# A change to a kernel

A Trainium2 kernel in Tile for eight cores. Each change is traced through the code before it is run; then its result is given, and at the end why.

## The inputs

From the reference program:

~~~python
kernel_name = 'mk_xattn_ffn_d1_seqx_r4_b780c4'
~~~

The reference program's inputs, by name, type and shape, before any split over the cores:

~~~text
x: bfloat16 [1, 2048, 256]
ctx_1024: bfloat16 [1, 1601, 256]
L0_xattn_Wq: bfloat16 [256, 256]
L0_xattn_bq: bfloat16 [256]
L0_xattn_Wk: bfloat16 [256, 256]
L0_xattn_bk: bfloat16 [256]
L0_xattn_Wv: bfloat16 [256, 256]
L0_xattn_bv: bfloat16 [256]
L0_xattn_Wo: bfloat16 [256, 256]
L0_xattn_bo: bfloat16 [256]
L0_ffn_w1: bfloat16 [1024, 256]
L0_ffn_b1: bfloat16 [1024]
L0_ffn_w2: bfloat16 [256, 1024]
L0_ffn_b2: bfloat16 [256]
~~~

## The kernel

This version passes the check below.

~~~python
import concourse.bass as bass
from concourse import mybir
from concourse.kernels.custom_comms.operand import get_peer_info
from concourse.libnrt import PhysicalAddress, logical_to_physical_core_id
from concourse.masks import make_identity
A = mybir.ActivationFunctionType
O = mybir.AluOpType
X = mybir.AxisListType.X
f32 = mybir.dt.float32
bf = mybir.dt.bfloat16
i32 = mybir.dt.int32
f16 = mybir.dt.float16
PSUM = bass.MemoryType.PSUM
S = 1601
NB = 13
NCH = 32
LAST = S - 12 * 128
MAGIC = 1536.0
BIG = 2.0**80
EPS = 1e-5
FLOOR1 = 256e-5 * EPS
FLOOR2 = 1e-5 * EPS**0.5
GROUPS = [list(range(8))]
def input_shard_spec():
    ax = ("core_a", "core_b", "hbm")
    return {
        "x": (None, ax, None),
        "L0_ffn_w1": (ax, None),
        "L0_ffn_w2": (None, ax),
    }
def kernel(tc, ins, outs):
    nc = tc.nc
    x, ctx = ins["x"], ins["ctx_1024"]
    wq, wk, wv, wo = (ins["L0_xattn_W" + c] for c in "qkvo")
    bq, bv, bo = (ins["L0_xattn_b" + c] for c in "qvo")
    w1, b1, w2, b2 = (ins["L0_ffn_" + n] for n in ("w1", "b1", "w2", "b2"))
    out = outs[0]
    with tc.sbuf_pool(name="sb", bufs=1) as p:
        def T(shape, dt, name):
            return p.tile(shape, dt, name=name)
        xs = T([128, 2, 256], bf, "xs")
        nc.sync.dma_start(out=xs[:], in_=x[0].rearrange("(p t) d -> p t d", t=2))
        brow = T([1, 3, 256], bf, "brow")
        wq_s = T([128, 2, 256], bf, "wq_s")
        wk_s = T([128, 2, 256], bf, "wk_s")
        nc.sync.dma_start(out=wq_s[:], in_=wq[:, :].rearrange("(k p) d -> p k d", p=128))
        nc.sync.dma_start(out=wk_s[:], in_=wk[:, :].rearrange("(k p) d -> p k d", p=128))
        cx = T([128, NB, 256], bf, "cx")
        for c in range(3):
            nc.sync.dma_start(
                out=cx[:, 4 * c : 4 * c + 4, :],
                in_=ctx[0, 512 * c : 512 * c + 512, :].rearrange("(j p) d -> p j d", p=128),
            )
            if c == 0:
                nc.sync.dma_start(out=brow[:, 0, :], in_=bq[None, :])
        nc.sync.dma_start(out=cx[:LAST, 12, :], in_=ctx[0, 1536:S, :])
        w1s = T([128, 256], bf, "w1s")
        w2s = T([128, 2, 128], bf, "w2s")
        nc.sync.dma_start(out=w1s[:], in_=w1[:, :])
        nc.sync.dma_start(out=w2s[:], in_=w2[:, :].rearrange("(k p) f -> p k f", p=128))
        wo_s = T([128, 2, 256], bf, "wo_s")
        wv_s = T([128, 2, 256], bf, "wv_s")
        nc.sync.dma_start(out=wo_s[:], in_=wo[:, :].rearrange("(k p) d -> p k d", p=128))
        nc.sync.dma_start(out=wv_s[:], in_=wv[:, :].rearrange("(k p) d -> p k d", p=128))
        nc.sync.dma_start(out=brow[:, 1, :], in_=bv[None, :])
        nc.sync.dma_start(out=brow[:, 2, :], in_=bo[None, :])
        b1r = T([128, 1024], bf, "b1r")
        nc.sync.dma_start(out=b1r[:], in_=b1[None, :].to_broadcast([128, 1024]))
        b2b = T([128, 256], bf, "b2b")
        G = nc.gpsimd
        idb = T([128, 128], bf, "idb")
        make_identity(nc, idb[:])
        warm = T([128, 512], bf, "warm")
        nc.vector.addr_align(256, offset=206, max_nops=0)
        nc.vector.memset(warm[:], 0.0)
        tiny = T([128, 1], f32, "tiny")
        nc.scalar.activation(out=tiny[:], in_=warm[:, 0:1], func=A.Exp)
        mhalf = T([128, 2], f32, "mhalf")
        nc.vector.memset(mhalf[:], -0.5)
        magic = T([128, 1], f32, "magic")
        nc.vector.memset(magic[:], MAGIC)
        phalf = T([128, 1], f32, "phalf")
        nc.vector.memset(phalf[:], 0.5)
        mone = T([128, 1], f32, "mone")
        nc.vector.memset(mone[:], -1.0)
        nmagic = T([128, 1], f32, "nmagic")
        nc.vector.memset(nmagic[:], -MAGIC)
        onesb = T([128, 128], bf, "onesb")
        nc.vector.memset(onesb[:], 1.0)
        onesf = T([128, 128], f32, "onesf")
        nc.vector.memset(onesf[:], 1.0)
        idh = T([128, 128], f16, "idh")
        nbig = T([128, 128], bf, "nbig")
        ctxT = [T([128, 2, 512 if c < 3 else LAST], bf, f"ctxT{c}") for c in range(4)]
        xnT = [T([128, 2, 128], bf, f"xnT{t}") for t in range(2)]
        wqk = T([128, 2, 256], bf, "wqk")
        qb = T([128, 2], f32, "qb")
        qT = [T([128, 2, 128], bf, f"qT{t}") for t in range(2)]
        part = T([128, 2], f32, "part")
        junk = T([128, 256], f32, "junk")
        tot = T([128, 2], f32, "tot")
        totg = T([128, 8, 2], f32, "totg")
        wraw = T([128, 512], bf, "wraw")
        bcol = T([128, 4], bf, "bcol")
        woT = T([128, 2, 256], bf, "woT")
        wvo = T([128, 2, 256], bf, "wvo")
        bsum = T([128, 256], f32, "bsum")
        slot = T([128, 512], bf, "slot")
        every = T([128, 8, 512], bf, "every")
        xn = [T([128, 256], bf, f"xn{t}") for t in range(2)]
        rs = [T([128, 1], f32, f"rs{t}") for t in range(2)]
        mv = [T([128, 2], f32, f"mv{t}") for t in range(2)]
        P = [[T([128, 512 if c < 3 else LAST], bf, f"P{t}{c}") for c in range(4)] for t in range(2)]
        E = [T([128, 512 if c < 3 else LAST], f32, f"E{c}") for c in range(4)]
        MK = [T([128, 512 if c < 3 else LAST], bf, f"MK{c}") for c in range(4)]
        M8 = [T([128, 32], f32, f"M8{t}") for t in range(2)]
        NM = [T([128, 1], f32, f"NM{t}") for t in range(2)]
        FL = T([128, NCH], bf, "FL")
        FI = T([1, 4], i32, "FI")
        FX = T([128, 2], bf, "FX")
        cand = [T([128, NCH, 8], f32, f"cand{t}") for t in range(2)]
        cand2 = T([128, NCH * 8], f32, "cand2")
        rsum = [T([128, 4], f32, f"rsum{t}") for t in range(2)]
        res = [T([128, 7, 256], bf, f"res{t}") for t in range(2)]
        wk1 = T([128, S], f32, "wk1")
        wk2 = T([128, S], f32, "wk2")
        wkp = T([128, S], bf, "wkp")
        cnt = T([128, 1], f32, "cnt")
        pp_cm = tc.psum_pool(name="ps", bufs=1)
        pp = pp_cm.__enter__()
        def B(tag, shape, dt):
            return pp.tile(shape, dt, name="p" + tag, tag=tag, bufs=1)
        ENG = {mybir.EngineType.PE, mybir.EngineType.Activation, mybir.EngineType.DVE, mybir.EngineType.Pool}
        with tc.manual_schedule(engines=ENG):
            pwarm = B("x", [128, 512], f32)
            def dummy(n):
                for i in range(n):
                    nc.tensor.matmul(pwarm[:], warm[:, 0:128], warm[:], start=True, stop=True)
            def lnstat(t):
                st = T([128, 6], f32, f"st{t}")
                nc.vector.bn_stats(out=st[:], in_=xs[:, t, :])
                nc.vector.bn_aggr(out=mv[t][:], in_=st[:])
                nc.vector.tensor_scalar(out=rs[t][:], in0=mv[t][:, 1:2], scalar1=EPS, scalar2=None, op0=O.add)
                G.tensor_tensor(out=rs[t][:], in0=rs[t][:], in1=mhalf[:, 0:1], op=O.pow)
            pcs = {}
            def ctx_t(c, half=None):
                if half is None:
                    pc = B(("a2", "x", "b1", "x")[c], [128, 2, 512], bf)
                    js, off = range(4 if c < 3 else 1), 0
                else:
                    pc = B(("a2", "a1")[half], [128, 2, 256], bf)
                    js, off = range(2 * half, 2 * half + 2), 256 * half
                for j in js:
                    rows = 128 if c < 3 else LAST
                    for k in range(2):
                        nc.tensor.transpose(
                            pc[:, k, j * 128 - off : j * 128 - off + rows],
                            cx[:rows, 4 * c + j, k * 128 : (k + 1) * 128],
                            idb[:rows, :rows],
                        )
                pcs[c, half] = pc
            def ctx_e(c, eng, half=None):
                w = 512 if c < 3 else LAST
                pc = pcs[c, half]
                d = slice(0, w) if half is None else slice(256 * half, 256 * half + 256)
                src = pc[:, :, :w] if half is None else pc[:]
                if eng == "v":
                    nc.vector.tensor_copy(out=ctxT[c][:, :, d], in_=src)
                else:
                    nc.scalar.activation(out=ctxT[c][:, :, d], in_=src, func=A.Copy)
            def xn_(t):
                nc.vector.tensor_scalar(
                    out=xn[t][:], in0=xs[:, t, :], scalar1=mv[t][:, 0:1], scalar2=rs[t][:],
                    op0=O.subtract, op1=O.mult,
                )
            pxt, pqs = {}, {}
            def xn_t(t):
                pxt[t] = B("b2", [128, 2, 128], bf)
                for k in range(2):
                    nc.tensor.transpose(pxt[t][:, k, :], xn[t][:, k * 128 : (k + 1) * 128], idb[:])
            def proj(t):
                for j in range(2):
                    pq = pqs[t, j] = B(("b0", "r" if t == 0 else "x")[j], [128, 128], f32)
                    for k in range(2):
                        nc.tensor.matmul(
                            pq[:], wqk[:, k, j * 128 : (j + 1) * 128], xnT[t][:, k, :], start=k == 0, stop=k == 1
                        )
            def qt(t, engs):
                for j in range(2):
                    if engs[j] == "v":
                        nc.vector.tensor_scalar(
                            out=qT[t][:, j, :], in0=pqs[t, j][:], scalar1=1.0 / 16, scalar2=qb[:, j : j + 1],
                            op0=O.mult, op1=O.add,
                        )
                    else:
                        nc.scalar.activation(
                            out=qT[t][:, j, :], in_=pqs[t, j][:], func=A.Identity, scale=1.0 / 16,
                            bias=qb[:, j : j + 1],
                        )
            SC = [[None] * 4, [None] * 4]
            def score(t, c):
                w = 512 if c < 3 else LAST
                if c < 3:
                    tl = B("ab"[t] + str(c), [128, 512], f32)
                    SC[t][c] = tl[:, :]
                else:
                    SC[t][c] = R[:, 65 * t : 65 * t + 65]
                parts = [slice(0, 256), slice(256, 512)] if (t, c) == (0, 0) else [slice(0, w)]
                for i, d in enumerate(parts):
                    for k in range(2):
                        nc.tensor.matmul(
                            SC[t][c][:, d], qT[t][:, k, :], ctxT[c][:, k, d], start=k == 0 and i == 0, stop=k == 1,
                            skip_group_check=True,
                        )
            def scan_steps(t, c):
                n = 10 if c < 3 else 2
                w = 512 if c < 3 else LAST
                for i in range(n):
                    lo, hi = w * i // n, w * (i + 1) // n
                    nc.vector.max(out=cand[t][:, 10 * c + i, :], in_=SC[t][c][:, lo:hi])
                    yield
            def scan(t, c):
                for _ in scan_steps(t, c):
                    pass
            def top32(t):
                m8 = M8[t]
                src = cand[t][:].rearrange("p a b -> p (a b)")
                nc.vector.max(out=m8[:, 0:8], in_=src)
                yield
                for r in range(3):
                    nc.vector.match_replace(
                        out=cand2[:], in_to_replace=m8[:, 8 * r : 8 * r + 8], in_values=src, imm_value=-3.0e38
                    )
                    yield
                    src = cand2[:]
                    nc.vector.max(out=m8[:, 8 * r + 8 : 8 * r + 16], in_=src)
                    if r < 2:
                        yield
            def hidden(t):
                nc.vector.tensor_scalar(
                    out=FL[:], in0=cand[t][:, :, 7], scalar1=M8[t][:, 31:32], scalar2=None, op0=O.is_gt, op1=O.add,
                    accum_out=FX[:, t : t + 1],
                )
            dummy(4)
            dummy(2)
            lnstat(0)
            lnstat(1)
            G.tensor_scalar(out=nbig[:], in0=idb[:], scalar1=-BIG, scalar2=None, op0=O.mult)
            G.dma_start(out=b2b[:], in_=b2[None, :].to_broadcast([128, 256]))
            pw = B("r", [128, 2, 256], f32)
            for i in range(2):
                for o in range(2):
                    nc.tensor.matmul(
                        pw[:, i, :], wq_s[:, o, i * 128 : (i + 1) * 128], wk_s[:, o, :], start=o == 0, stop=o == 1
                    )
            nc.scalar.activation(out=wqk[:], in_=pw[:], func=A.Copy)
            xn_(0)
            pm = B("b1", [128, 512], f32)
            for i in range(2):
                nc.tensor.matmul(
                    pm[:, i : i + 1], brow[:, 0, i * 128 : (i + 1) * 128], onesb[0:1, 0:1], start=True, stop=True
                )
            nc.vector.tensor_copy(out=bcol[:, 0:2], in_=pm[:, 0:2])
            xn_t(0)
            nc.vector.tensor_copy(out=xnT[0][:], in_=pxt[0][:])
            for j in range(2):
                for o in range(2):
                    nc.tensor.matmul(
                        pm[:, 4 + j : 5 + j], wk_s[:, o, j * 128 : (j + 1) * 128], bcol[:, o : o + 1],
                        start=o == 0, stop=o == 1,
                    )
            nc.vector.tensor_scalar(out=qb[:], in0=pm[:, 4:6], scalar1=1.0 / 16, scalar2=None, op0=O.mult)
            ctx_t(0, 0)
            ctx_e(0, "v", 0)
            proj(0)
            ctx_t(0, 1)
            qt(0, "sv")
            ctx_e(0, "v", 1)
            xn_(1)
            ctx_t(1)
            ctx_e(1, "s")
            score(0, 0)
            ctx_t(2)
            xn_t(1)
            ctx_e(2, "s")
            scan(0, 0)
            score(0, 1)
            ctx_t(3)
            score(0, 2)
            nc.scalar.activation(out=xnT[1][:], in_=pxt[1][:], func=A.Copy)
            ctx_e(3, "s")
            proj(1)
            qt(1, "ss")
            R = B("r", [128, 512], f32)
            score(1, 3)
            score(0, 3)
            pt = B("x", [128, 512], bf)
            for k in range(2):
                nc.tensor.transpose(pt[:, k * 128 : k * 128 + 128], w1s[:, k * 128 : (k + 1) * 128], idb[:])
                nc.tensor.transpose(pt[:, 256 + k * 128 : 384 + k * 128], w2s[:, k, :], idb[:])
            nc.scalar.activation(out=junk[:], in_=w1s[:], func=A.Abs, accum_out=part[:, 0:1])
            nc.scalar.activation(out=junk[:], in_=w2s[:], func=A.Abs, accum_out=part[:, 1:2])
            nc.scalar.activation(out=wraw[:], in_=pt[:], func=A.Copy)
            scan(0, 1)
            scan(0, 2)
            scan(0, 3)
            scan_b = [scan_steps(1, c) for c in range(4)]
            next(scan_b[3])
            g_0 = top32(0)
            next(g_0)
            score(1, 0)
            pm = B("b2", [128, 512], f32)
            nc.tensor.matmul(pm[:, 0:2], onesf[:], part[:], start=True, stop=True)
            for i in range(2):
                nc.tensor.matmul(
                    pm[:, 2 + i : 3 + i], brow[:, 1, i * 128 : (i + 1) * 128], onesb[0:1, 0:1], start=True, stop=True
                )
            nc.scalar.activation(out=tot[:], in_=pm[:, 0:2], func=A.Copy)
            nc.scalar.activation(out=bcol[:, 2:4], in_=pm[:, 2:4], func=A.Copy)
            pt = B("x", [128, 2, 256], bf)
            for k in range(2):
                for c in range(2):
                    nc.tensor.transpose(
                        pt[:, k, c * 128 : c * 128 + 128], wo_s[:, c, k * 128 : (k + 1) * 128], idb[:]
                    )
            nc.scalar.activation(out=woT[:], in_=pt[:], func=A.Copy)
            nc.scalar.activation(out=NM[0][:], in_=M8[0][:, 0:1], func=A.Copy, scale=-1.0)
            score(1, 1)
            score(1, 2)
            pv = B("x", [128, 2, 256], f32)
            for k in range(2):
                for o in range(2):
                    nc.tensor.matmul(
                        pv[:, k, :], wv_s[:, o, k * 128 : (k + 1) * 128], woT[:, o, :], start=o == 0, stop=o == 1
                    )
            nc.scalar.activation(out=wvo[:], in_=pv[:], func=A.Copy)
            pb_ = R[:, 256:512]
            for o in range(2):
                nc.tensor.matmul(
                    pb_, bcol[:, 2 + o : 3 + o].to_broadcast([128, 128]), woT[:, o, :], start=False, stop=False,
                    skip_group_check=True,
                )
            nc.tensor.matmul(pb_, onesb[0:1, :], brow[:, 2, :], start=False, stop=True, skip_group_check=True)
            nc.scalar.activation(out=bsum[:], in_=pb_, func=A.Copy)
            def maskexp(t, cs):
                for c in cs:
                    nc.scalar.activation(out=MK[c][:], in_=SC[t][c], func=A.Relu, scale=-1.0, bias=M8[t][:, 31:32])
                    nc.tensor.matmul(SC[t][c], nbig[:], MK[c][:], start=False, stop=True, skip_group_check=True)
            def expsum(t, c):
                nc.scalar.activation(
                    out=P[t][c][:], in_=SC[t][c], func=A.Exp, bias=NM[t][:], accum_out=rsum[t][:, c : c + 1]
                )
            def keep_warm(n, bank="x"):
                pd = B(bank, [128, 512], f32)
                for i in range(n):
                    nc.tensor.matmul(pd[:], warm[:, 0:128], warm[:], start=True, stop=True)
            def one_scan():
                for g_ in scan_b:
                    try:
                        next(g_)
                        return True
                    except StopIteration:
                        pass
                return False
            def run(*gs):
                gs = list(gs)
                while gs:
                    for g_ in list(gs):
                        try:
                            next(g_)
                        except StopIteration:
                            gs.remove(g_)
            one_scan()
            for _ in g_0:
                one_scan()
            maskexp(0, range(4))
            while one_scan():
                pass
            Z = [[T([128, 1], f32, f"z{t}_{i}") for i in range(32)] for t in range(2)]
            def fill():
                hidden(0)
                yield
                nc.vector.tensor_copy(out=idh[:], in_=idb[:])
                yield
                nc.vector.tensor_reduce(out=Z[0][26][:], in_=rsum[0][:], axis=X, op=O.add)
                yield
                nc.vector.reciprocal(out=Z[0][27][:], in_=Z[0][26][:])
            def expe(c):
                nc.scalar.activation(out=E[c][:], in_=SC[1][c], func=A.Exp, bias=NM[1][:])
            g_t = top32(1)
            next(g_t)
            for c in range(4):
                expsum(0, c)
            nc.scalar.activation(out=NM[1][:], in_=M8[1][:, 0:1], func=A.Copy, scale=-1.0)
            run(g_t, fill())
            keep_warm(2)
            with tc.collective(replica_groups=GROUPS, shared_outs=[totg[:]], sems=1) as cc:
                inc = cc.remote_dma_broadcast_einops(totg[:], tot[:], remote_sem=cc.sems[0], repeat="R p f -> S p R f")
                cc.wait_inc(cc.sems[0], inc, acquire=[totg[:]])
            ws = T([128, 2], f32, "ws")
            ws4 = T([128, 4, 2], f32, "ws4")
            G.tensor_tensor(out=ws4[:], in0=totg[:, 0:4, :], in1=totg[:, 4:8, :], op=O.add)
            G.tensor_tensor(out=ws4[:, 0:2, :], in0=ws4[:, 0:2, :], in1=ws4[:, 2:4, :], op=O.add)
            G.tensor_tensor(out=ws[:], in0=ws4[:, 0, :], in1=ws4[:, 1, :], op=O.add)
            G.tensor_scalar(out=ws[:], in0=ws[:], scalar1=1.0 / 262144, scalar2=1e-5, op0=O.mult, op1=O.max)
            wsk = T([128, 1], f32, "wsk")
            G.tensor_scalar(out=wsk[:], in0=ws[:, 0:1], scalar1=1.0 / 256, scalar2=None, op0=O.mult)
            winv = T([128, 1], f32, "winv")
            idw = T([128, 128], f32, "idw")
            G.tensor_tensor(out=winv[:], in0=wsk[:], in1=mone[:], op=O.pow)
            hi = T([128, 2], f32, "hi")
            lo = T([128, 2], f32, "lo")
            G.tensor_scalar(out=hi[:], in0=ws[:], scalar1=0.5, scalar2=None, op0=O.mult)
            G.tensor_scalar(out=lo[:], in0=ws[:], scalar1=-0.5, scalar2=None, op0=O.mult)
            tn = T([128, 512], bf, "tn")
            xb = T([128, 2, 256], f32, "xb")
            for i in range(2):
                d = slice(256 * i, 256 * i + 256)
                G.tensor_scalar(out=slot[:, d], in0=wraw[:, d], scalar1=hi[:, i : i + 1], scalar2=None, op0=O.is_gt)
                G.tensor_scalar(out=tn[:, d], in0=wraw[:, d], scalar1=lo[:, i : i + 1], scalar2=None, op0=O.is_lt)
            G.tensor_tensor(out=slot[:, 0:512], in0=slot[:, 0:512], in1=tn[:], op=O.subtract)
            with tc.collective(replica_groups=GROUPS, shared_outs=[every[:]], sems=1) as cc:
                inc = cc.remote_dma_broadcast_einops(every[:], slot[:], remote_sem=cc.sems[0], repeat="R p f -> S p R f")
                G.tensor_scalar(out=idw[:], in0=idb[:], scalar1=winv[:], scalar2=None, op0=O.mult)
                for t in range(2):
                    G.tensor_tensor(out=xb[:, t, :], in0=xs[:, t, :], in1=bsum[:], op=O.add)
                cc.wait_inc(cc.sems[0], inc, acquire=[every[:]])
            w1T = every[:, :, 0:256].rearrange("p r (k f) -> p k r f", k=2)
            w2T = every[:, :, 256:512]
            ys = [T([128, 256], bf, f"y{t}") for t in range(2)]
            TG = [("a0", "a1", "a2", "x"), ("b0", "b1", "b2", "r")]
            PT = [T([128, NB, 128], bf, f"PT{t}") for t in range(2)]
            D = [{} for _ in range(2)]
            sqj = T([128, 256], bf, "sqj")
            x1s = [T([128, 256], f32, f"x1{t}") for t in range(2)]
            x1bs = [T([128, 256], f32, f"x1b{t}") for t in range(2)]
            cens = [T([128, 256], f32, f"cen{t}") for t in range(2)]
            q1s = [T([128, 256], f16, f"q1{t}") for t in range(2)]
            q1Ts = [T([128, 2, 128], bf, f"q1T{t}") for t in range(2)]
            dgs = [T([128, 128], bf, f"dg{t}") for t in range(2)]
            ges = [T([128, 1025], f32, f"ge{t}") for t in range(2)]
            for t in range(2):
                G.memset(ges[t][:, 1024:1025], FLOOR2)
            sqs = [T([128, 512], bf, f"sq{h}") for h in range(2)]
            q2s = [T([128, 1024], f16, f"q2{t}") for t in range(2)]
            q2Ts = [T([128, 8, 128], bf, f"q2T{t}") for t in range(2)]
            V = nc.vector
            def pt_t(t, c):
                if c < 3:
                    D[t]["pb", c] = B(TG[t][c], [128, 5, 128], bf)
                pb = D[t]["pb", min(c, 2)]
                if c < 3:
                    for j in range(4):
                        nc.tensor.transpose(pb[:, j, :], P[t][c][:, j * 128 : j * 128 + 128], idb[:])
                else:
                    pb = D[t]["pb", 3] = pb[:, 4, :] if t == 0 else B("r", [128, 128], bf)
                    nc.tensor.transpose(pb[:LAST, :], P[t][3][:], idb[:])
            def pt_e(t, c, engs):
                pb = D[t]["pb", c]
                prs = [(PT[t][:, 4 * c : 4 * c + 4, :], pb[:, 0:4, :])]
                if c == 2:
                    prs.append((PT[t][:LAST, 12, :], D[t]["pb", 3][:LAST, :]))
                for (o_, i_), eng in zip(prs, engs):
                    if eng == "v":
                        V.tensor_copy(out=o_, in_=i_)
                    else:
                        nc.scalar.activation(out=o_, in_=i_, func=A.Copy)
            uTs = [T([128, 2, 128], bf, f"uT{t}") for t in range(2)]
            def attn(t, c, pu=None, js=None):
                js = js or range(4 * c, 4 * c + 4 if c < 2 else NB)
                if pu is None and js[0] == 0:
                    D[t]["pu"] = B(TG[t][0], [128, 2, 128], f32)
                pu = D[t]["pu"] if pu is None else pu
                for j in js:
                    rows = 128 if j < 12 else LAST
                    for dk in range(2):
                        nc.tensor.matmul(
                            pu[:, dk, :], cx[:rows, j, dk * 128 : (dk + 1) * 128], PT[t][:rows, j, :],
                            start=j == 0 and dk == 0, stop=j == NB - 1 and dk == 1, skip_group_check=True,
                        )
            def ut(t, eng):
                if eng == "v":
                    V.tensor_copy(out=uTs[t][:], in_=D[t]["pu"][:])
                else:
                    nc.scalar.activation(out=uTs[t][:], in_=D[t]["pu"][:], func=A.Copy)
            vx = [T([128, 2, 256], bf, f"vx{i}") for i in range(2)]
            pvx = {}
            def vals(h):
                pb = pvx[h] = B(("x", "a1")[h], [128, 2, 256], f32)
                for i in range(2):
                    n = 256 * h + 128 * i
                    for k in range(2):
                        nc.tensor.matmul(
                            pb[:, i, :], ctxT[2][:, k, n : n + 128], wvo[:, k, :], start=k == 0, stop=k == 1
                        )
            def vals_e(h):
                nc.scalar.activation(out=vx[h][:], in_=pvx[h][:], func=A.Copy)
            def attn_v(js):
                if js[0] == 10:
                    D[1]["pa"] = B(TG[1][1], [128, 512], f32)
                for j in js:
                    nc.tensor.matmul(
                        D[1]["pa"][:, 0:256], PT[1][:, j, :], vx[j // 2 - 4][:, j % 2, :], start=j == 10, stop=False
                    )
            def proj_o(t, first=True):
                if first:
                    D[t]["pa"] = B("a2", [128, 512], f32)
                for k in range(2):
                    nc.tensor.matmul(
                        D[t]["pa"][:, 0:256], uTs[t][:, k, :], wvo[:, k, :], start=k == 0 and first, stop=k == 1
                    )
            def s_rinv(t):
                V.tensor_reduce(out=Z[t][26][:], in_=rsum[t][:], axis=X, op=O.add)
                V.reciprocal(out=Z[t][27][:], in_=Z[t][26][:])
            def s_x1(t):
                V.scalar_tensor_tensor(
                    out=x1s[t][:], in0=D[t]["pa"][:, 0:256], scalar=Z[t][27][:], in1=xb[:, t, :], op0=O.mult, op1=O.add,
                    accum_out=Z[t][6][:],
                )
            def s_cen(t):
                V.tensor_scalar(
                    out=cens[t][:], in0=x1s[t][:], scalar1=256.0, scalar2=Z[t][6][:], op0=O.mult, op1=O.subtract
                )
            def s_cmax(t):
                V.tensor_reduce(out=Z[t][8][:], in_=cens[t][:], axis=X, op=O.max, apply_absolute_value=True)
            def s_var(t):
                nc.scalar.activation(
                    out=sqj[:], in_=cens[t][:], func=A.Square, scale=1.0 / 4096, accum_out=Z[t][7][:]
                )
            def s_sd(t):
                z = Z[t]
                G.tensor_scalar(
                    out=z[9][:], in0=z[7][:], scalar1=1.0 + EPS, scalar2=EPS**2, op0=O.mult, op1=O.add
                )
                G.tensor_tensor(out=z[10][:], in0=z[9][:], in1=phalf[:], op=O.pow)
            def s_a1(t):
                z = Z[t]
                V.reciprocal(out=z[15][:], in_=z[10][:])
                G.tensor_scalar(
                    out=dgs[t][:], in0=idw[:], scalar1=z[12][:], scalar2=z[10][:], op0=O.mult, op1=O.mult
                )
                G.tensor_scalar(
                    out=z[13][:], in0=z[11][:], scalar1=z[15][:], scalar2=wsk[:], op0=O.mult, op1=O.mult
                )
            def s_q1(t):
                z = Z[t]
                V.tensor_scalar(
                    out=z[11][:], in0=z[8][:], scalar1=FLOOR1, scalar2=1.0 / 127, op0=O.max, op1=O.mult
                )
                V.reciprocal(out=z[12][:], in_=z[11][:])
                V.tensor_scalar(out=q1s[t][:], in0=cens[t][:], scalar1=z[12][:], scalar2=MAGIC, op0=O.mult, op1=O.add)
            def s_x1b(t):
                G.tensor_tensor(out=x1bs[t][:], in0=x1s[t][:], in1=b2b[:], op=O.add)
            def s_q1p(t):
                pb = D[t]["p1"] = B(TG[t][1], [128, 2, 128], f16)
                for k in range(2):
                    nc.tensor.transpose(pb[:, k, :], q1s[t][:, k * 128 : (k + 1) * 128], idh[:])
            def s_q1t(t, eng):
                pb = D[t]["p1"]
                if eng == "v":
                    V.tensor_scalar(out=q1Ts[t][:], in0=pb[:], scalar1=-MAGIC, scalar2=None, op0=O.add)
                else:
                    nc.scalar.activation(out=q1Ts[t][:], in_=pb[:], func=A.Identity, bias=nmagic[:])
            def ffn1(t, h):
                ph = D[t]["ph", h] = B(TG[t][2 + h], [128, 512], f32)
                for k in range(2):
                    nc.tensor.matmul(
                        ph[:], q1Ts[t][:, k, :], w1T[:, k, 4 * h : 4 * h + 4, :], start=k == 0, stop=False
                    )
            def ffn1b(t, h):
                nc.tensor.matmul(
                    D[t]["ph", h][:], dgs[t][:], b1r[:, 512 * h : 512 * h + 512], start=False, stop=True
                )
            def gelu(t, h):
                d = slice(512 * h, 512 * h + 512)
                nc.scalar.activation(out=ges[t][:, d], in_=D[t]["ph", h][:], func=A.Gelu, scale=Z[t][13][:])
            def gsq(t, h, eng="s"):
                d = slice(512 * h, 512 * h + 512)
                if eng == "s":
                    nc.scalar.activation(
                        out=sqs[h][:], in_=ges[t][:, d], func=A.Square, scale=1.0 / 32, accum_out=Z[t][18 + h][:]
                    )
                else:
                    V.scalar_tensor_tensor(
                        out=sqs[h][:], in0=ges[t][:, d], scalar=1.0 / 1024, in1=ges[t][:, d], op0=O.mult, op1=O.mult,
                        accum_out=Z[t][18 + h][:],
                    )
            def gmax(t, h):
                V.tensor_reduce(
                    out=Z[t][16 + h][:], in_=ges[t][:, 512 * h : 512 + 513 * h], axis=X, op=O.max,
                    apply_absolute_value=True,
                )
            def s_q2(t):
                z = Z[t]
                V.tensor_scalar(
                    out=z[22][:], in0=z[17][:], scalar1=z[16][:], scalar2=1.0 / 127, op0=O.max, op1=O.mult
                )
                yield
                V.reciprocal(out=z[25][:], in_=z[22][:])
            def s_ms(t, eng=V):
                z = Z[t]
                eng.tensor_scalar(out=z[20][:], in0=z[18][:], scalar1=EPS, scalar2=z[19][:], op0=O.add, op1=O.add)
                yield
                G.tensor_tensor(out=z[21][:], in0=z[20][:], in1=mhalf[:, 0:1], op=O.pow)
            def s_q2b(t, cols):
                z = Z[t]
                n = 0
                for eng, w in cols:
                    if eng in "vg":
                        (V if eng == "v" else G).tensor_scalar(
                            out=q2s[t][:, n : n + w], in0=ges[t][:, n : n + w], scalar1=z[25][:], scalar2=MAGIC,
                            op0=O.mult, op1=O.add,
                        )
                    else:
                        nc.scalar.activation(
                            out=q2s[t][:, n : n + w], in_=ges[t][:, n : n + w], func=A.Identity, scale=z[25][:],
                            bias=magic[:],
                        )
                    n += w
            def s_a2(t):
                z = Z[t]
                V.tensor_scalar(
                    out=z[30][:], in0=z[21][:], scalar1=z[22][:], scalar2=ws[:, 1:2], op0=O.mult, op1=O.mult
                )
            def s_q2p(t, h):
                pb = D[t]["p2", h] = B(TG[t][h], [128, 4, 128], f16)
                for r in range(4):
                    nc.tensor.transpose(pb[:, r, :], q2s[t][:, 512 * h + 128 * r : 512 * h + 128 * r + 128], idh[:])
            def s_q2t(t, h, lo, hi, eng):
                src = D[t]["p2", h][:, lo - 4 * h : hi - 4 * h, :]
                if eng == "v":
                    V.tensor_scalar(out=q2Ts[t][:, lo:hi, :], in0=src, scalar1=-MAGIC, scalar2=None, op0=O.add)
                else:
                    nc.scalar.activation(out=q2Ts[t][:, lo:hi, :], in_=src, func=A.Identity, bias=nmagic[:])
            def ffn2(t, lo, hi):
                if lo == 0:
                    D[t]["pf"] = B(TG[t][2], [128, 512], f32)
                for r in range(lo, hi):
                    nc.tensor.matmul(
                        D[t]["pf"][:, 0:256], q2Ts[t][:, r, :], w2T[:, r, :], start=r == 0, stop=r == 7
                    )
            def s_y(t):
                V.scalar_tensor_tensor(
                    out=ys[t][:], in0=D[t]["pf"][:, 0:256], scalar=Z[t][30][:], in1=x1bs[t][:], op0=O.mult, op1=O.add
                )
            def stt(c):
                V.scalar_tensor_tensor(
                    out=P[1][c][:], in0=SC[1][c], scalar=M8[1][:, 31:32], in1=E[c][:],
                    op0=O.is_ge, op1=O.mult, accum_out=rsum[1][:, c : c + 1],
                )
            def recount(t):
                for c in range(4):
                    w = 512 if c < 3 else LAST
                    sc = B(("a0", "a1", "b2", "r")[c], [128, 512], f32)[:, :w]
                    for k in range(2):
                        nc.tensor.matmul(sc, qT[t][:, k, :], ctxT[c][:, k, :], start=k == 0, stop=k == 1)
                    nc.scalar.activation(out=wk1[:, 512 * c : 512 * c + w], in_=sc, func=A.Copy)
                V.tensor_scalar(
                    out=wkp[:], in0=wk1[:], scalar1=M8[t][:, 31:32], scalar2=-32.0, op0=O.is_ge, op1=O.add,
                    accum_out=cnt[:],
                )
                pc = B("x", [128, 512], f32)
                nc.tensor.matmul(pc[0:1, 0:1], onesf[:, 0:1], cnt[:], start=True, stop=True)
                nc.scalar.activation(out=FI[:, 3:4], in_=pc[0:1, 0:1], func=A.Copy)
            def redo(t):
                src = wk1
                V.max(out=M8[t][:, 0:8], in_=src[:])
                for r in range(3):
                    V.match_replace(
                        out=wk2[:], in_to_replace=M8[t][:, 8 * r : 8 * r + 8], in_values=src[:], imm_value=-3.0e38
                    )
                    src = wk2
                    V.max(out=M8[t][:, 8 * r + 8 : 8 * r + 16], in_=src[:])
                nc.scalar.activation(out=NM[t][:], in_=M8[t][:, 0:1], func=A.Copy, scale=-1.0)
                nc.scalar.activation(out=wk2[:], in_=wk1[:], func=A.Exp, bias=NM[t][:])
                V.scalar_tensor_tensor(
                    out=wkp[:], in0=wk1[:], scalar=M8[t][:, 31:32], in1=wk2[:], op0=O.is_ge, op1=O.mult,
                    accum_out=Z[t][26][:],
                )
                V.reciprocal(out=Z[t][27][:], in_=Z[t][26][:])
                for lo, hi in ((0, 8), (8, 13)):
                    pb = B("x", [128, 8, 128], bf)
                    for j in range(lo, hi):
                        rows = 128 if j < 12 else LAST
                        nc.tensor.transpose(pb[:rows, j - lo, :], wkp[:, 128 * j : 128 * j + rows], idb[:])
                    n = min(hi, 12) - lo
                    nc.scalar.activation(out=PT[t][:, lo : lo + n, :], in_=pb[:, 0:n, :], func=A.Copy)
                nc.scalar.activation(out=PT[t][:LAST, 12, :], in_=pb[:LAST, 4, :], func=A.Copy)
                pu = D[t]["pu"] if t else B("a0", [128, 2, 128], f32)
                for c in range(3):
                    attn(t, c, pu)
                nc.scalar.activation(out=uTs[t][:], in_=pu[:], func=A.Copy)
                for k in range(2):
                    nc.tensor.matmul(
                        D[t]["pa"][:, 0:256], uTs[t][:, k, :], wvo[:, k, :], start=k == 0, stop=k == 1
                    )
                if t == 0:
                    s_x1(0)
                    s_cen(0)
                    s_cmax(0)
                    s_var(0)
            E_ = mybir.EngineType
            def flags(i):
                return nc.values_load(
                    FI[0:1, i : i + 1], engines=[E_.PE, E_.Activation, E_.DVE, E_.Pool], min_val=0, max_val=1 << 18,
                    skip_runtime_bounds_check_because="only compared with zero",
                )
            for c in range(4):
                pt_t(0, c)
            pt_e(0, 0, "s")
            pt_e(0, 1, "s")
            expe(0)
            stt(0)
            pt_e(0, 2, "ss")
            expe(1)
            hidden(1)
            stt(1)
            expe(2)
            stt(2)
            vals(0)
            attn(0, 0)
            attn(0, 1)
            vals(1)
            attn(0, 2)
            pt_t(1, 0)
            pf_ = B("a2", [128, 512], f32)
            nc.tensor.matmul(pf_[0:1, 0:2], onesb[:, 0:1], FX[:], start=True, stop=True)
            for t in range(2):
                nc.tensor.matmul(pf_[0:1, 2:3], onesb[:, 0:1], FX[:, t : t + 1], start=t == 0, stop=t == 1)
            ut(0, "s")
            nc.scalar.activation(out=FI[:, 0:3], in_=pf_[0:1, 0:3], func=A.Copy)
            expe(3)
            pt_e(1, 0, "s")
            vals_e(1)
            pt_t(1, 1)
            proj_o(0)
            stt(3)
            pt_t(1, 2)
            attn(1, 0)
            pt_t(1, 3)
            s_x1(0)
            V.tensor_reduce(out=Z[1][26][:], in_=rsum[1][:], axis=X, op=O.add)
            pt_e(1, 1, "v")
            s_cen(0)
            V.reciprocal(out=Z[1][27][:], in_=Z[1][26][:])
            pt_e(1, 2, "ss")
            vals_e(0)
            attn(1, 1)
            attn(1, 2, js=(12,))
            attn_v((10, 11))
            rv = flags(2)
            ut(1, "s")
            attn_v((8, 9))
            proj_o(1, False)
            s_cmax(0)
            s_var(0)
            with tc.If(rv > 0):
                for t in range(2):
                    rt = flags(t)
                    with tc.If(rt > 0):
                        recount(t)
                        ru = flags(3)
                        with tc.If(ru > 0):
                            redo(t)
            nc.scalar.activation(out=tiny[:], in_=E[3][:, 0:1], func=A.Gelu)
            s_q1(0)
            s_sd(0)
            s_x1(1)
            s_q1p(0)
            s_q1t(0, "v")
            s_cen(1)
            s_a1(0)
            s_cmax(1)
            s_var(1)
            keep_warm(2, "b0")
            ffn1(0, 0)
            ffn1b(0, 0)
            gelu(0, 0)
            ffn1(0, 1)
            s_q1(1)
            s_sd(1)
            s_a1(1)
            ffn1b(0, 1)
            s_q1p(1)
            s_q1t(1, "v")
            gelu(0, 1)
            gmax(0, 0)
            ffn1(1, 0)
            ffn1b(1, 0)
            s_x1b(0)
            s_x1b(1)
            gmax(0, 1)
            ffn1(1, 1)
            ffn1b(1, 1)
            keep_warm(1, "a2")
            gsq(0, 0)
            gsq(0, 1)
            gelu(1, 0)
            gelu(1, 1)
            g_q = s_q2(0)
            next(g_q)
            g_m = s_ms(0)
            next(g_m)
            run(g_q)
            s_q2b(0, (("v", 256), ("g", 256), ("g", 512)))
            run(g_m)
            gmax(1, 0)
            s_q2p(0, 0)
            s_q2p(0, 1)
            s_q2t(0, 0, 0, 4, "s")
            s_q2t(0, 1, 4, 8, "s")
            gmax(1, 1)
            run(s_q2(1))
            s_q2b(1, (("v", 512), ("g", 512)))
            gsq(1, 0)
            gsq(1, 1)
            ffn2(0, 0, 6)
            s_q2p(1, 0)
            s_q2p(1, 1)
            ffn2(0, 6, 8)
            s_a2(0)
            s_q2t(1, 0, 0, 4, "v")
            s_y(0)
            s_q2t(1, 1, 4, 8, "s")
            run(s_ms(1, G))
            s_a2(1)
            ffn2(1, 0, 8)
            s_y(1)
        pp_cm.__exit__(None, None, None)
        ov = out[0].rearrange("(r p t) d -> t p r d", r=8, t=2)
        with tc.collective(replica_groups=GROUPS, shared_outs=[r_[:] for r_ in res], sems=2) as cc:
            cc.wait_entry_barrier(synchronizes=[])
            for t in range(2):
                for arm in tc.SwitchCoreId([mybir.EngineType.Pool, mybir.EngineType.SP], n=128):
                    r = arm.logical % 8
                    cores = [
                        PhysicalAddress.from_phys(
                            logical_to_physical_core_id(arm.logical - r + i), node_id=arm.node_id_4
                        )
                        for i in range(8)
                    ]
                    if r == 0:
                        nc.sync.dma_start(out=ov[t][:, 0], in_=ys[t][:])
                        if t == 1:
                            total = sum(get_peer_info(c, arm.pa).peer_dma_mask.bit_count() for c in cores[1:])
                            for u in range(2):
                                cc.wait_inc(cc.sems[u], total, acquire=[res[u][:]])
                                nc.sync.dma_start(out=ov[u][:, 1:8], in_=res[u][:])
                    else:
                        peer = get_peer_info(arm.pa, cores[0])
                        cc.remote_dma(
                            res[t][:, r - 1, :], ys[t][:], remote_sem=cc.sems[t], pid=peer.peer_pid,
                            routing_id=peer.peer_routing_id, dma_engine_mask=peer.peer_dma_mask,
                        )
~~~

## The check

Each version is built for the chip and then run in the instruction-level simulator with its race detector on. The run must end, and the outputs must be finite and agree with the reference within bounds. A version can fail by a data race, a semaphore race, a deadlock, NaN or inf, wrong values, a read of memory that it has not written, or a refusal by the build. The simulator fills memory that was never written with NaN and refuses most reads of bytes that still belong to an earlier tile. Tile gives a tile its slot at its first write; tiles of one tag take their slots in the order in which the code first writes them, while other ready work may be reordered; a deadlock over slots is found when the kernel is built.

## Change 1, to the kernel above

~~~diff
--- before.py
+++ after.py
@@ -483,24 +483,23 @@
                     V.tensor_copy(out=uTs[t][:], in_=D[t]["pu"][:])
                 else:
                     nc.scalar.activation(out=uTs[t][:], in_=D[t]["pu"][:], func=A.Copy)
-            vx = [T([128, 2, 256], bf, f"vx{i}") for i in range(2)]
+            vx = T([128, 2, 256], bf, "vx")
             pvx = {}
-            def vals(h):
-                pb = pvx[h] = B(("x", "a1")[h], [128, 2, 256], f32)
+            def vals():
+                pvx[0] = B("a1", [128, 2, 256], f32)
                 for i in range(2):
-                    n = 256 * h + 128 * i
                     for k in range(2):
                         nc.tensor.matmul(
-                            pb[:, i, :], ctxT[2][:, k, n : n + 128], wvo[:, k, :], start=k == 0, stop=k == 1
-                        )
-            def vals_e(h):
-                nc.scalar.activation(out=vx[h][:], in_=pvx[h][:], func=A.Copy)
-            def attn_v(js):
-                if js[0] == 10:
-                    D[1]["pa"] = B(TG[1][1], [128, 512], f32)
-                for j in js:
+                            pvx[0][:, i, :], ctxT[2][:, k, 256 + 128 * i : 384 + 128 * i], wvo[:, k, :],
+                            start=k == 0, stop=k == 1,
+                        )
+            def vals_e():
+                nc.scalar.activation(out=vx[:], in_=pvx[0][:], func=A.Copy)
+            def attn_v():
+                D[1]["pa"] = B(TG[1][1], [128, 512], f32)
+                for i in range(2):
                     nc.tensor.matmul(
-                        D[1]["pa"][:, 0:256], PT[1][:, j, :], vx[j // 2 - 4][:, j % 2, :], start=j == 10, stop=False
+                        D[1]["pa"][:, 0:256], PT[1][:, 10 + i, :], vx[:, i, :], start=i == 0, stop=False
                     )
             def proj_o(t, first=True):
                 if first:
@@ -686,19 +685,15 @@
                     n = min(hi, 12) - lo
                     nc.scalar.activation(out=PT[t][:, lo : lo + n, :], in_=pb[:, 0:n, :], func=A.Copy)
                 nc.scalar.activation(out=PT[t][:LAST, 12, :], in_=pb[:LAST, 4, :], func=A.Copy)
-                pu = D[t]["pu"] if t else B("a0", [128, 2, 128], f32)
+                if t == 1:
+                    attn(1, 0)
+                    return
+                pu = B("a0", [128, 2, 128], f32)
                 for c in range(3):
-                    attn(t, c, pu)
-                nc.scalar.activation(out=uTs[t][:], in_=pu[:], func=A.Copy)
-                for k in range(2):
-                    nc.tensor.matmul(
-                        D[t]["pa"][:, 0:256], uTs[t][:, k, :], wvo[:, k, :], start=k == 0, stop=k == 1
-                    )
-                if t == 0:
-                    s_x1(0)
-                    s_cen(0)
-                    s_cmax(0)
-                    s_var(0)
+                    attn(0, c, pu)
+                nc.scalar.activation(out=uTs[0][:], in_=pu[:], func=A.Copy)
+                proj_o(0)
+                s_x1(0)
             E_ = mybir.EngineType
             def flags(i):
                 return nc.values_load(
@@ -717,10 +712,9 @@
             stt(1)
             expe(2)
             stt(2)
-            vals(0)
             attn(0, 0)
             attn(0, 1)
-            vals(1)
+            vals()
             attn(0, 2)
             pt_t(1, 0)
             pf_ = B("a2", [128, 512], f32)
@@ -731,7 +725,7 @@
             nc.scalar.activation(out=FI[:, 0:3], in_=pf_[0:1, 0:3], func=A.Copy)
             expe(3)
             pt_e(1, 0, "s")
-            vals_e(1)
+            vals_e()
             pt_t(1, 1)
             proj_o(0)
             stt(3)
@@ -741,19 +735,8 @@
             s_x1(0)
             V.tensor_reduce(out=Z[1][26][:], in_=rsum[1][:], axis=X, op=O.add)
             pt_e(1, 1, "v")
-            s_cen(0)
-            V.reciprocal(out=Z[1][27][:], in_=Z[1][26][:])
+            rv = flags(2)
             pt_e(1, 2, "ss")
-            vals_e(0)
-            attn(1, 1)
-            attn(1, 2, js=(12,))
-            attn_v((10, 11))
-            rv = flags(2)
-            ut(1, "s")
-            attn_v((8, 9))
-            proj_o(1, False)
-            s_cmax(0)
-            s_var(0)
             with tc.If(rv > 0):
                 for t in range(2):
                     rt = flags(t)
@@ -762,12 +745,21 @@
                         ru = flags(3)
                         with tc.If(ru > 0):
                             redo(t)
+            s_cen(0)
+            V.reciprocal(out=Z[1][27][:], in_=Z[1][26][:])
+            s_cmax(0)
+            s_var(0)
+            attn(1, 1)
+            attn(1, 2, js=(8, 9, 12))
+            ut(1, "s")
+            attn_v()
             nc.scalar.activation(out=tiny[:], in_=E[3][:, 0:1], func=A.Gelu)
             s_q1(0)
             s_sd(0)
+            s_q1p(0)
+            proj_o(1, False)
+            s_q1t(0, "v")
             s_x1(1)
-            s_q1p(0)
-            s_q1t(0, "v")
             s_cen(1)
             s_a1(0)
             s_cmax(1)
~~~

### Trace

1. The diff, hunk by hunk.
 - `vx` becomes one tile of two 256-column blocks. `vals()` uses only tag `a1` and keys 256..511 of chunk 2. `attn_v()` covers blocks 10 and 11 with a fresh `D[1]["pa"]` on `b1`.
 - `redo`: for t=1 it ends after `attn(1, 0)`. For t=0 it ends with `ut`-like copy, `proj_o(0)`, `s_x1(0)`.
 - `vals(0)` goes, and `vals()` takes the place of `vals(1)`.
 - `vals_e()` takes the place of `vals_e(1)`.
 - `rv = flags(2)` and the `If` move up. Centring, reciprocal, `attn(1, 1)`, the rest of attention and `ut(1)` move below the `If`.
 - `s_q1p(0)` and `s_q1t(0)` move ahead of `s_x1(1)`, around `proj_o(1, False)`.

2. Key coverage. `ctxT[2]` holds keys 1024..1535. For i=0, columns 256..383 are keys 1280..1407, which is block 10; i=1 gives block 11. `attn(1,0)` covers blocks 0-3, `attn(1,1)` covers 4-7, and `js=(8, 9, 12)` covers the rest. Together with `attn_v` each of the 13 blocks is counted once. Block 12 uses `rows = LAST` = 65, matching `PT[1][:LAST, 12, :]`.

3. PSUM flags. In `pu` the only start is `j == 0 and dk == 0`. It clears the bits of bank b0 on all four quadrants, so dk=1 of block 0 finds clear bits and overwrites; later blocks add. In `pa`, i=0 starts, i=1 adds, and `proj_o(1, False)` has `start=k == 0 and first` = False, so it adds over the same 256 columns. The Trainium skill's PSUM page gives this rule for unflagged matmuls. No other group opens in b1 between them.

4. Tags at `vals()`. Bank a1 last held `D[0]["pb",1]`, read by `pt_e(0, 1, "s")`, issued earlier. `vals_e()` is on ScalarE after `pt_e(1, 0, "s")`, before the `If`. The a1 tile is thus free for `recount`'s `B("a1")` and for `s_q1p(0)`. Tag x loses one user; its next is `recount`'s `pc` or `ffn1(0,1)`.

5. Could the moved `If` hold slots for ever? `recount` takes a0, a1, b2, r and x.
 - a0: `D[0]["pu"]`, read by `ut(0, "s")` earlier.
 - b2 and r: `D[1]["pb",2]` and `D[1]["pb",3]`, both read by `pt_e(1, 2, "ss")`, which stands before the `If`.
 - a1: see step 4.
 `D[1]["pa"]` on b1 is now first written after the `If`, and b1's transposes were read by `pt_e(1, 1, "v")`. No slot is held by something behind the branch.

6. Is the flag ready at the earlier load? `FI[:, 0:3]` is written by ScalarE just after `ut(0, "s")`, from `pf_`, whose inputs `FX` come from `hidden(0)` and `hidden(1)`. All precede `flags(2)` in code, and Tile adds the waits. `FI[:, 3:4]` is written in `recount` before `flags(3)`.

7. `redo(0)`. `proj_o(0)` with `first=True` rebinds `D[0]["pa"]` to a new a2 tile. The earlier a2 tile's last reader is the `s_x1(0)` before the `If`. The new tile is written by k=0 with start and read by the inner `s_x1(0)`, all in the same branch. No line after the `If` reads `D[0]["pa"]`; the next a2 tile is `ffn1(0, 0)`. `x1s[0]` and `Z[0][6]` keep their tiles, written on both paths. `s_cen(0)`, `s_cmax(0)`, `s_var(0)` now run afterwards, so removing them from `redo` loses nothing.

8. `redo(1)` calls `attn(1, 0)` with no `pu`. The line `if pu is None and js[0] == 0: D[t]["pu"] = B(TG[t][0], ...)` rebinds `D[1]["pu"]` while the branch is being traced. After the `If`, `attn(1, 1)`, the second `attn` and `ut(1)` all name the new tile. Question: what if the branch is not taken?

9. Slots first. The old `pu` tile's last access is the outer `attn(1, 0)`, before the `If`, so it can be released and the new tile gets the single b0 slot. Tag, shape and dtype agree, so the address is identical. No cycle arises.

10. Values next. On the untaken path the bank holds the sums of blocks 0-3 with bits set over all 256 columns. Block 4 has start False, so it adds onto them; the new name points at the same bytes. Between the two, nothing else is written to b0: `recount` has no b0 and `redo` touches it only through this `attn`. On the taken path block 0 starts again from the new `PT[1]`, and later blocks add to that. Both totals are right.

11. Ownership. `ut(1)` reads bytes that `attn(1, 1)` has by then written under the new name, all 128 partitions and both dk halves. The remaining exposure is the accumulate itself: on the untaken path it adds to data written under the old name. The bits say written, and the add takes place in PSUM; TensorE has no PSUM read port. Whether the simulator counts that add as a read of an older tile is not shown by the printed lines. This stays the weakest point.

12. Ordering of that add: both matmuls are TensorE, and the skill's TensorE page says MATMULs start and complete in program order, so there is no race.

13. Redone softmax for t=1: `redo` rewrites `Z[1][26]`, and the moved `V.reciprocal` after the `If` reads it, giving the same `Z[1][27]`. On the untaken path the `tensor_reduce` before the `If` supplies it.

14. New order after the `If`. TensorE: `attn`, `attn_v`, `s_q1p(0)`, `proj_o(1)`. VectorE: `s_cen(0)`, reciprocal, `s_cmax(0)`, `s_q1(0)`, `s_q1t(0)`, `s_x1(1)`. `s_q1p(0)` needs `q1s[0]`; `s_q1t` needs `s_q1p(0)`; `s_x1(1)` needs `proj_o(1)`, which needs `ut(1)` on ScalarE behind `s_var(0)`. Every wait points backwards. `keep_warm(2, "b0")` takes b0 after `ut(1)`; `s_q1p(1)` takes b1 after `s_x1(1)`.

15. Operand legality: `vx[:]` receives a [128, 2, 256] PSUM copy, and no GpSimd line gains a PSUM operand. The change frees 1 KiB per partition.

16. Weighing. Slots, flags, key coverage and orders close. The riskiest new access is `attn(1, 1)` adding into a tile first written only inside an untaken branch; it is closed in value by the single b0 slot and the bits left by the outer `attn(1, 0)`. Should the simulator refuse that add, the failure would be G. The forecast is a pass, with that doubt kept.

Verdict before the run: it passes the check (chance of passing: 56 in 100).

### Result

The version read memory that it had not written, or went out of bounds.

~~~text
concourse.bass_interp.WorkerFailure: Worker process crashed during simulation: 1 (exit code 1), 3 (exit code 1), 4 (exit code 1), 5 (exit code 1), 7 (exit code 1), 8 (exit code 1)
Worker 1 raised RuntimeError: Attempt to read data for psum tensor pb0_861 (id: 55) accessed memory that's potentially conflicting with
- pb0_680 (line 132, id: 37)
(The other workers' errors are in this exception's `raised`, and on stderr.)
~~~

## Trying a fix

Step 11 names it: the refused read of `pb0_861` is likely `attn(1, 1)` adding into the b0 tile rebound in `redo(1)`, its bytes still belonging to `pb0_680`, the outer `attn(1, 0)`'s tile. Passing the existing `D[1]["pu"]` keeps one tile on both paths.

~~~diff
--- before.py
+++ after.py
@@ -687,5 +687,5 @@
                 nc.scalar.activation(out=PT[t][:LAST, 12, :], in_=pb[:LAST, 4, :], func=A.Copy)
                 if t == 1:
-                    attn(1, 0)
+                    attn(1, 0, D[1]["pu"])
                     return
                 pu = B("a0", [128, 2, 128], f32)
~~~

With the branch untaken or taken, block 4 adds into the tile that the outer `attn(1, 0)` wrote, and `ut(1, "s")` reads that tile. It now holds b0 across the `If`, but `recount` and `redo` ask for no other b0 tile, so no slot cycle arises. Block 0's start restarts the sum in the branch. The remaining doubt is a second fault in the new order that the crash hid; a pass is likely. Chance of passing: 90 in 100.

The patched version passed the check.

The run confirms the patch (the patched version was not run on a chip). It removes what the check refused: the sums keep one owner over both paths. Addresses and arithmetic stay as they were, so on a chip the program would do the same as before, and the patch changes only what the check sees. It adds no order that the code did not need and gives up no part of the change. The other rebinding in `redo`, `proj_o(0)`, needs no mending, since nothing after the `If` reads `D[0]["pa"]`.

## Why change 1 failed

The deciding rule is stated for the check: most reads of bytes that still belong to an earlier tile are refused. That an add into PSUM counts as such a read follows from the refused read of `pb0_861` and from the patch that passed with only this binding changed. The helper's `D[t]["pu"] = B(TG[t][0], ...)` runs while the kernel is built, whether or not the branch is later taken. Before the change, `pu = D[t]["pu"] if t else B("a0", [128, 2, 128], f32)` kept the outer tile for t=1, and no matmul after the `If` added into it.

On a chip (not run) tag `b0` has one slot, the bytes are the same, and matmuls complete in program order by the TensorE page. The sums would come out right on both paths, so only the checker objects.

The trace in hindsight. Step 11 reached the exact access, "on the untaken path it adds to data written under the old name", then left open whether that add counts as a read, and step 16 forecast a pass. The PSUM page says that a matmul without `first_mm` accumulates onto the PSUM element where its bit is set, so its result depends on the old bytes. That TensorE has no PSUM read port describes the hardware, not the checker's ownership rule.

Step 10 was right about values, but equal addresses do not transfer ownership. Step 9's release of the old tile was a reason for concern: data still needed lay under a name with no later accessor. The guard `if pu is None and js[0] == 0:` and the former `pu = D[t]["pu"] if t else` showed the difference before the run, and the patched version brings that binding back.

To carry over. When a helper that allocates a tile is called inside a runtime branch, check which tile the code after the branch names, and whether the untaken path has written it under that name. An accumulating matmul counts as a read here.
